# A change to a kernel

A Trainium2 kernel in Tile. Each change is traced through the code before it is run; then its result is given, and at the end why.

## The inputs

The reference program's inputs, by name, type and shape:

~~~text
x: float32 [128, 64, 128]
ctx_1024: float32 [128, 64, 128]
mask_1xS2_if1: int32 [1, 64]
L0_xattn_ln1_g: float32 [128]
L0_xattn_ln1_b: float32 [128]
L0_xattn_w_qkv: float32 [384, 128]
L0_xattn_w_prj1: float32 [128, 128]
L0_xattn_b_prj1: float32 [128]
L0_xattn_ln2_g: float32 [128]
L0_xattn_ln2_b: float32 [128]
L0_xattn_w_q: float32 [128, 128]
L0_xattn_w_kv: float32 [256, 128]
L0_xattn_w_prj2: float32 [128, 128]
L0_xattn_b_prj2: float32 [128]
L0_xattn_ln3_g: float32 [128]
L0_xattn_ln3_b: float32 [128]
L0_xattn_w_fc1: float32 [512, 128]
L0_xattn_b_fc1: float32 [512]
L0_xattn_w_fc2: float32 [128, 512]
L0_xattn_b_fc2: float32 [128]
L1_xattn_norm_w: float32 [128]
L1_xattn_Wq: float32 [128, 128]
L1_xattn_Wkv: float32 [256, 128]
L1_xattn_Wo: float32 [128, 128]
L2_xattn_Wqkv: float32 [128, 384]
L2_xattn_Wo1: float32 [128, 128]
L2_xattn_bo1: float32 [128]
L2_xattn_g1: float32 [128]
L2_xattn_b1: float32 [128]
L2_xattn_Wq: float32 [128, 128]
L2_xattn_Wk: float32 [128, 128]
L2_xattn_Wv: float32 [128, 128]
L2_xattn_Wo2: float32 [128, 128]
L2_xattn_bo2: float32 [128]
L2_xattn_g2: float32 [128]
L2_xattn_b2: float32 [128]
L2_xattn_W1: float32 [128, 512]
L2_xattn_bf1: float32 [512]
L2_xattn_W2: float32 [512, 128]
L2_xattn_bf2: float32 [128]
L2_xattn_g3: float32 [128]
L2_xattn_b3: float32 [128]
L3_xattn_Wqkv: float32 [128, 384]
L3_xattn_bqkv: float32 [384]
L3_xattn_Wos: float32 [128, 128]
L3_xattn_bos: float32 [128]
L3_xattn_Wq: float32 [128, 128]
L3_xattn_bq: float32 [128]
L3_xattn_Wkv: float32 [128, 256]
L3_xattn_bkv: float32 [256]
L3_xattn_Woc: float32 [128, 128]
L3_xattn_boc: float32 [128]
L3_xattn_W1: float32 [128, 512]
L3_xattn_b1: float32 [512]
L3_xattn_W2: float32 [512, 128]
L3_xattn_b2: float32 [128]
~~~

## The kernel

This version passes the check below. Parts that the changes do not touch are left out, as marked.

~~~python
import collections
import types
from contextlib import ExitStack
import numpy as np
import concourse.bass as bass
import concourse.tile as tile
from concourse import mybir
from concourse._compat import with_exitstack
from concourse.masks import make_identity
F32 = mybir.dt.float32
F32R = mybir.dt.float32r
BF16 = mybir.dt.bfloat16
I32 = mybir.dt.int32
AF = mybir.ActivationFunctionType
ALU = mybir.AluOpType
AX = mybir.AxisListType
PSUM = bass.MemoryType.PSUM
P = 128
SEQ = 64
HEADS = 16
HD = 8
NT = 4
GT = NT * P
GB = GT // SEQ
NU = 2
SG = GB // NU
TU = SG * SEQ
NP = HEADS // 2
NPAIR = GB // 2
NC = NP // 2
HID = 512
NC4 = HID // P
SCALE = HD ** -0.5
BIG = 2.0 ** 100
NQ = 4
NK = HEADS // NQ
QUART = P // NK
R_PAD, R_MAX = 0, 49
R_STEP = 11
R_LAST = (3 * NK - 1) * R_STEP
LAG = 3
W_COLS = {
    0: dict(wq1=(0, 128), wk1=(128, 128), wv1=(256, 128), wo1=(384, 128), wq2=(512, 128), wk2=(640, 128),
            wv2=(768, 128), wo2=(896, 128), fc2=(1024, 512)),
    1: dict(wq=(0, 128), wqr=(128, 128), wk=(256, 128), wkr=(384, 128), wv=(512, 128), wo=(640, 128)),
}
W_COLS[2] = W_COLS[3] = W_COLS[0]
W_WIDTH = 1536
W_PUT = {0: ("wq1", "wk1", "wq2", "wk2"), 1: ("wq", "wqr", "wk", "wkr")}
W_PUT[2] = W_PUT[3] = W_PUT[0]
COLS = ["L0_ln1_g", "L0_ln1_b", "L0_ln2_g", "L0_ln2_b", "L0_ln3_g", "L0_ln3_b", "L1_norm_w",
        "L2_g1", "L2_b1", "L2_g2", "L2_b2", "L3_bq1", "L3_bk1", "L3_bq2", "L3_bk2",
        "L3_bv1", "L3_bv2",
        *[f"L{n}_bf1_{c}" for n in (0, 2, 3) for c in range(NC4)]]
B_PUT = ("L3_bq1", "L3_bk1", "L3_bq2", "L3_bk2")
ROWS = ["L0_bo1", "L0_bo2", "L0_bf2", "L2_bo1", "L2_g1", "L2_b1", "L2_bo2", "L2_g2", "L2_b2", "L2_bf2",
        "L2_g3", "L2_b3", "L3_bo1", "L3_bo2", "L3_bf2"]
K_COS, K_SIN, K_CAUSAL, K_WIDTH = 0, 64, 128, 192
VO = HD + 1
VW = 16
BUFS = dict(
    m=3, s=1, w=1, st=3, mv=3, rstd=3, xn=2, hT=3, ctx=3, t=2, mx=2, d=2, mt=2, ms=2, e=4, a=2, rs=2, o=2, oT=2,
    bv=1, mask_t=1, qk=4,
    n=1, qx=3, kx=2, v=3, mr=4,
)
LAID_OUT = ("n", "qx", "kx", "v", "mr")
IN_TURN = [kind for kind in BUFS if kind != "m"]
class Buf:
    def __init__(self, kind=None):
        self.kind, self.writers, self.readers, self.users, self.t = kind, [], [], set(), None
class Part:
    def __init__(self, engine, us, run, block, form):
        self.engine, self.us, self.run, self.block, self.form = engine, us, run, block, form
        self.before, self.after = set(), []
class Plan:
    AFTER = dict(PE=0.3, DVE=0.15, ACT=0.15, POOL=0.15, SP=0.1)
    SWITCH, SAME, HURRY, HOLD_UP, DMA_LAG, KB_US, PERIOD = 0.15, 3.0, 12.0, 0.4, 2.2, 230.0, 11.0
    def __init__(self):
        self.parts, self.block = [], 0
    def add(self, engine, us, run, reads=(), writes=(), fresh=(), form=None, kb=0, hurry=False):
        p = Part(engine, us, run, self.block, form)
        p.fresh, p.kb, p.hurry = tuple(fresh), kb, hurry
        for b in reads:
            p.before.update(b.writers)
        for b in writes:
            p.before.update(b.writers, b.readers)
        for b in reads:
            b.readers.append(p)
        for b in writes:
            if b.readers:
                b.writers, b.readers = [], []
            b.writers.append(p)
        for b in (*reads, *writes):
            if b.kind:
                b.users.add(p)
        p.before.discard(p)
        for q in p.before:
            q.after.append(p)
        self.parts.append(p)
        return p
    def length(self, p):
        return p.us + (self.DMA_LAG + p.kb / self.KB_US if p.engine == "SP" else 0.0)
    def order(self):
# ... lines 104 to 109 left out
        turn = {}
# ... lines 111 to 121 left out
        turn = dict.fromkeys(turn, 0)
# ... lines 123 to 127 left out
        def begin_at(p):
            at = p.ready
            for kind, n in p.need.items():
                if p.turn.get(kind, turn.get(kind)) != turn.get(kind) or len(free[kind]) < n:
                    return None
                at = max(at, *free[kind][:n])
            return at
        while len(out) < len(self.parts):
            started, later = False, []
            for engine in list(queues):
# ... lines 138 to 177 left out
                for q in p.after:
                    q.waits -= 1
                    q.ready = max(q.ready, end + (self.AFTER[engine] if q.engine != engine or engine == "SP" else 0.0))
                    if not q.waits:
                        queues.setdefault(q.engine, []).append(q)
                out.append(p)
                started = True
            if not started:
                assert later, "the plan is stuck"
                now = min(later)
        self.span = now
        return out
@with_exitstack
def kernel_body(ctx, tc, x, ctxT, mask, w0, w1, w2, w3, f0, f2, f3, cols, rows, consts, factors, out):
    nc = tc.nc
    ng = x.shape[0] // GT
    cp = ctx.enter_context(tc.tile_pool(name="const", bufs=1))
    pools = {}
    for kind, n in BUFS.items():
        if kind in LAID_OUT:
            continue
        space = {"space": PSUM} if kind in ("m", "s", "w") else {}
        pools[kind] = ctx.enter_context(tc.tile_pool(name=f"p_{kind}", bufs=n, **space))
    def make(b, shape, dtype, name):
        b.t = pools[b.kind].tile(shape, dtype, tag=b.kind, name=name)
        return b.t
    ps = ctx.enter_context(tc.tile_pool(name="ps", bufs=1, space=PSUM))
    averages = ps.tile([P, GT], F32, tag="averages", name="averages")
    x_dram = x.rearrange("(g t p) d -> g p t d", t=NT, p=P)
    out_dram = out.rearrange("(g t p) d -> g p t d", t=NT, p=P)
    xs = [cp.tile([P, NT, P], F32, tag=f"x{g}", name=f"x{g}") for g in range(ng)]
    col_sb = cp.tile([P, len(COLS)], F32, tag="cols", name="col_sb")
    col_put = cp.tile([P, len(B_PUT)], F32, tag="col_put", name="col_put")
    row_sb = cp.tile([P, len(ROWS) * P], F32, tag="rows", name="row_sb")
    const_sb = cp.tile([P, K_WIDTH], F32, tag="consts", name="const_sb")
    mask_i = cp.tile([P, SEQ], I32, tag="mask_i", name="mask_i")
    ws = [cp.tile([P, W_WIDTH], F32, tag=f"w{i}", name=f"w{i}") for i in range(2)]
    w_put = [cp.tile([P, 4, P], F32, tag=f"wp{i}", name=f"wp{i}") for i in range(2)]
    f_high, f_low = (cp.tile([P, HID], F32R, tag=f"f_{t}", name=f"f_{t}") for t in ("high", "low"))
    ident = cp.tile([P, P], F32, tag="ident", name="ident")
    ident_b = cp.tile([P, P], BF16, tag="ident_b", name="ident_b")
    nhalf = cp.tile([P, NT], F32, tag="nhalf", name="nhalf")
    wide = cp.tile([P, BUFS["kx"] + BUFS["qx"], NQ, GT], F32, tag="wide", name="wide")
    vbds = [cp.tile([P, NPAIR, HEADS, 2, VO], F32, tag=f"v{i}", name=f"v{i}") for i in range(BUFS["v"])]
    ones = cp.tile([P, 2 * NQ * SEQ], BF16, tag="ones", name="ones")
    minus = cp.tile([P, SEQ], BF16, tag="minus", name="minus")
    minus_row = cp.tile([P, 1], F32, tag="minus_row", name="minus_row")
    mrs = [cp.tile([P, NQ, TU], BF16, tag=f"mr{i}", name=f"mr{i}") for i in range(BUFS["mr"])]
    pad = cp.tile([P, SEQ], F32, tag="pad", name="pad")
    pad_neg = cp.tile([P, SEQ], BF16, tag="pad_neg", name="pad_neg")
    self_sees = cp.tile([P, SEQ], F32, tag="self_sees", name="self_sees")
    plan = Plan()
    add = plan.add
    X = [Buf() for _ in range(ng)]
    W, WP = [Buf(), Buf()], [Buf(), Buf()]
    F, COL, COLP, CONST, MASKI, IDENT, IDENTB, PADS = (Buf() for _ in range(8))
    ROW = {name: Buf() for name in ROWS}
    MASKS = {"causal": Buf(), "self": Buf(), None: None, "cross": PADS}
    def wt(n, name):
        start, width = W_COLS[n][name]
        return ws[n % 2][:, start:start + width]
    def wp(n, name):
        return w_put[n % 2][:, W_PUT[n].index(name)]
    def load_weights(n):
        w, to = (w0, w1, w2, w3)[n], ws[n % 2]
        width, at = w.shape[1], 0
        for name, (start, cols_in) in W_COLS[n].items():
            if name.startswith("wo"):
                for h in range(2):
                    nc.sync.dma_start(
                        to[h * SEQ:(h + 1) * SEQ, start:start + P],
                        bass.AP(
                            tensor=w.tensor, offset=w.offset + at + h * P,
                            ap=[[VW * width, HEADS // 2], [width, HD], [1, P]],
                        ),
                    )
                at += 2 * P
            else:
                nc.sync.dma_start(to[:, start:start + cols_in], w[:, at:at + cols_in])
                at += cols_in
    def put_weights(n, name):
        w = wt(n, name).rearrange("p (k h d) -> p k d h", k=NK, d=HD)
        to = wp(n, name).rearrange("p (k d h) -> p k d h", k=NK, d=HD)
        if name.startswith("wq"):
            nc.vector.tensor_scalar(to, w, SCALE, None, ALU.mult)
        else:
            nc.vector.tensor_copy(to, w)
    def plan_weights(n):
        add("SP", 1.0, lambda: load_weights(n), writes=[W[n % 2]], kb=700)
        for name in W_PUT[n]:
            add("DVE", 0.3, lambda name=name: put_weights(n, name), [W[n % 2]], [WP[n % 2]])
    def put_rows(to, of, width, per_head=True):
        step = of.ap[0][0]
        for k in range(NK):
            nc.sync.dma_start(to[k * QUART:(k + 1) * QUART], bass.AP(
                tensor=of.tensor, offset=of.offset + (k * QUART * step if per_head else 0),
                ap=[[step, HD], [HD * step if per_head else 0, NQ], [1, width]],
            ))
    def plan_mlp_weights(n):
        fc = Buf("xn")
        def load():
            nc.sync.dma_start(make(fc, [P, HID], F32, "fc"), {0: f0, 2: f2, 3: f3}[n])
        def terms():
            nc.vector.tensor_copy(f_high, fc.t)
            nc.vector.tensor_tensor(f_low, fc.t, f_high.bitcast(F32), ALU.subtract)
        add("SP", 0.09, load, writes=[fc], fresh=[fc], kb=256)
        add("DVE", 1.2, terms, [fc], [F])
    def col(name):
        i = COLS.index(name)
        return col_sb[:, i:i + 1]
    def row(name):
        i = ROWS.index(name)
        return row_sb[:, i * P:(i + 1) * P].unsqueeze(1).to_broadcast([P, NT, P])
# ... lines 291 to 293 left out
    masks = {
        (name, side): cp.tile([P, SEQ], BF16, tag=f"{name}_{side}", name=f"{name}_{side}")
        for name in ("causal", "self") for side in "qk"
    }
    def plan_mask(name, sees, reads):
        mt_, pm = Buf("mask_t"), Buf("m")
        def lay_out():
            m = make(mt_, [P, 2, SEQ], F32, "mask_t")
            nc.vector.tensor_scalar(m, sees.unsqueeze(1).to_broadcast([P, 2, SEQ]), 1.0, BIG, ALU.subtract, ALU.mult)
            nc.vector.tensor_copy(masks[name, "q"], m[:, 0, :])
        def turn():
            nc.tensor.transpose(make(pm, [P, P], F32, "pm"), mt_.t.rearrange("p e k -> p (e k)"), ident)
        add("DVE", 0.5, lay_out, reads, [mt_, MASKS[name]], [mt_])
        add("PE", 0.3, turn, [mt_, IDENT], [pm], [pm])
        add("DVE", 0.3, lambda: nc.vector.tensor_copy(masks[name, "k"], pm.t[:, 0:SEQ]), [pm], [MASKS[name]])
    def lay_out_pads():
        nc.vector.tensor_copy(pad, mask_i)
        nc.vector.tensor_scalar(pad_neg, pad, 1.0, BIG, ALU.subtract, ALU.mult)
        nc.vector.tensor_mul(self_sees, causal, pad)
    def plan_normalized(g, eps, rms=False):
        xg = xs[g]
        st, mv, rstd, xn = Buf("st"), Buf("mv"), Buf("rstd"), Buf("xn")
        def stats(ts):
            if ts[0] == 0:
                make(st, [P, NT, 6], F32, "st")
            for t in ts:
                nc.vector.bn_stats(st.t[:, t, :], xg[:, t, :])
        def gathered():
            make(mv, [P, NT, 2], F32, "mv")
            for t in range(NT):
                nc.vector.bn_aggr(mv.t[:, t, :], st.t[:, t, :])
        def spread():
            r = make(rstd, [P, NT], F32, "rstd")
            if rms:
                nc.gpsimd.tensor_tensor(r, mv.t[:, :, 0], mv.t[:, :, 0], ALU.mult)
                nc.gpsimd.tensor_tensor(r, r, mv.t[:, :, 1], ALU.add)
                nc.gpsimd.tensor_scalar(r, r, eps, None, ALU.add)
            else:
                nc.gpsimd.tensor_scalar(r, mv.t[:, :, 1], eps, None, ALU.add)
            nc.gpsimd.tensor_tensor(r, r, nhalf, ALU.pow)
        def scaled(ts):
            if ts[0] == 0:
                make(xn, [P, NT, P], F32, "xn")
            for t in ts:
                r = rstd.t[:, t:t + 1]
                if rms:
                    nc.vector.tensor_scalar(xn.t[:, t, :], xg[:, t, :], r, None, ALU.mult)
                else:
                    nc.vector.tensor_scalar(xn.t[:, t, :], xg[:, t, :], mv.t[:, t, 0:1], r, ALU.subtract, ALU.mult)
# ... lines 343 to 348 left out
        return xn
    def plan_transposed(src, reads, dst, evacuate):
        pt = Buf("m")
        def turn():
            make(pt, [P, NT, P], F32, "pt")
            make(dst, [P, GT], F32, "turned")
            for t in range(NT):
                nc.tensor.transpose(pt.t[:, t, :], src()[:, t, :], ident)
        add("PE", 0.5, turn, [*reads, IDENT], [pt], [pt, dst], "full")
        add("ACT", 0.68, lambda: evacuate(dst.t, pt.t.rearrange("p t d -> p (t d)")), [pt], [dst])
    def plan_affine(g, xn, gain, bias):
        xg = xs[g]
        add("POOL", 1.28, lambda: nc.gpsimd.tensor_tensor(xg, xn.t, row(gain), ALU.mult), [xn, ROW[gain]], [X[g]])
        add("POOL", 1.28, lambda: nc.gpsimd.tensor_tensor(xg, xg, row(bias), ALU.add), [ROW[bias]], [X[g]])
    def plan_hidden(s, g, out_bias, kind="hT"):
        xg = xs[g]
        norm = s["norm"]
# ... lines 366 to 368 left out
        src, reads, xn = (lambda: xg), [X[g]], None
# ... lines 370 to 374 left out
        hT = Buf(kind)
# ... lines 376 to 380 left out
            add("POOL", 1.28, lambda: nc.gpsimd.tensor_tensor(xg, xg, row(out_bias), ALU.add), [ROW[out_bias]], [X[g]])
        return hT
    def in_sequences(a):
        return a.rearrange("p (b k) -> p b k", b=GB)
    def tokens_of(b):
        return slice(b * SEQ, (b + 1) * SEQ)
    def plan_operand(side, both, n, w, wr, src, bias=None, pad_by=None):
        a, b, r = Buf("m"), Buf("m"), Buf("t")
        to = lambda: both.t[:, side]
        def project(out, w, i, first=False):
            if first and i == 0:
                for pm in (a, b) if wr is not None else (a,):
                    make(pm, [P, GT], F32, "pm")
                if side == 0:
                    make(both, [P, 2, GT], F32, "qk")
                if wr is not None:
                    make(r, [P, GT], F32, "t")
            half = slice(i * TU, (i + 1) * TU)
            nc.tensor.matmul(out.t[:, half], w, src.t[:, half], start=True, stop=True)
        mine = Buf()
        done = lambda: both.users.add(plan.parts[-1])
        fresh = [a, *([both] if side == 0 else []), *([b, r] if wr is not None else [])]
        for i in range(2):
            add("PE", 0.48, lambda i=i: project(a, w, i, True), [src, WP[n % 2]], [a, r, both], [] if i else fresh, "full")
        if wr is not None:
            for i in range(2):
                add("PE", 0.48, lambda i=i: project(b, wr, i), [src, WP[n % 2]], [b, r], form="full")
            add("DVE", 0.7, lambda: nc.vector.tensor_tensor(
                in_sequences(to()), in_sequences(a.t), rope_cos, ALU.mult), [a, CONST], [mine])
            done()
            add("DVE", 0.7, lambda: nc.vector.tensor_tensor(
                in_sequences(r.t), in_sequences(b.t), rope_sin, ALU.mult), [b, CONST], [r])
            add("POOL", 1.28, lambda: nc.gpsimd.tensor_tensor(to(), to(), r.t, ALU.add), [r], [mine])
        elif pad_by is not None:
            add("DVE", 0.7, lambda: nc.vector.tensor_tensor(
                in_sequences(to()), in_sequences(a.t), by_seq(pad_by), ALU.mult), [a, PADS], [mine])
        elif bias is not None:
            add("ACT", 0.7, lambda: nc.scalar.activation(to(), a.t, AF.Identity, bias=bias), [a, COLP], [mine])
        else:
            add("ACT", 0.6, lambda: nc.scalar.copy(to(), a.t), [a], [mine])
        done()
        return mine
    counts = dict(kx=0, qx=0, v=0, mr=0)
    def next_of(kind):
        i = counts[kind] % BUFS[kind]
        counts[kind] += 1
        return i
    def plan_spread(both, k, q):
        kx, qx, placed = Buf("kx"), Buf("qx"), Buf()
        def place():
            i, j = next_of("kx"), BUFS["kx"] + next_of("qx")
            kx.t, qx.t = wide[:, i], wide[:, j]
            row = wide.ap[0][0]
            for h in range(NQ):
                to = bass.AP(
                    tensor=wide.tensor, offset=wide.offset + h * row + i * NQ * GT + h * GT,
                    ap=[[NQ * row, QUART], [(j - i) * NQ * GT, 2], [1, GT]],
                )
                nc.sync.dma_start(to, both.t[h::NQ])
        add("SP", 2.2, place, [k, q, both], [placed, kx, qx], [kx, qx], kb=512)
        return kx, qx
    def quarter(k, rows=QUART):
        return slice(k * QUART, k * QUART + rows)
    def mask_steps(mask, side, to, kp):
        for i in range(2):
            k = 2 * kp + i
            for c in range(2):
                out = to[c * SEQ:(c + 1) * SEQ, i]
                if mask == "cross":
                    one = quarter(k, 1)
                    keys = pad_neg[one].unsqueeze(1).to_broadcast([1, 2 * NQ, SEQ])
                    pair = (ones[one, 0:SEQ], keys) if side == 0 else (pad_neg[one], ones[one])
                else:
                    half = slice(i * SEQ, (i + 1) * SEQ)
                    m = masks[mask, "qk"[side]][half].unsqueeze(1).to_broadcast([SEQ, 2 * NQ, SEQ])
                    pair = ident_b[half, half], m
                yield out, pair[0], pair[1], True, False
    def score_steps(f, kp, to):
        if f.mask:
            yield from mask_steps(f.mask, 0, to, kp)
        for t in range(2):
            for i in range(2):
                k = 2 * kp + i
                for c in range(2):
                    tokens = tokens_of(SG * f.u + 2 * t + c)
                    yield (to[c * SEQ:(c + 1) * SEQ, i, t], f.both.t[quarter(k), 1, tokens],
                           f.kx.t[quarter(k), :, tokens], not f.mask, t == 1 or not f.mask)
# ... lines 468 to 483 left out
    def plan_pair(new, old):
        for step in range(2):
# ... lines 486 to 526 left out
                add("DVE", 1.25, lambda sc=sc, kn=kn: nc.vector.tensor_reduce(
                    new.mx.t[:, :, 2 * kn:2 * kn + 2].rearrange("p t k h -> p k t h"), sc.t, AX.X, ALU.max
                ), [sc], [new.mx], hurry=True)
            if old:
                plan.block = old.block
                add("ACT", 1.02, lambda sw=sw, ko=ko: nc.scalar.activation(
                    old.es[ko].t.rearrange("p i h n q -> p (i h n q)"), sw.t.rearrange("p i h n q -> p (i h n q)"), AF.Exp
                ), [sw], [old.es[ko]], hurry=True)
        if new:
            plan.block = new.block
            plan_maxima(new)
        if old:
            plan.block = old.block
            plan_averages(old)
    def plan_maxima(f):
        d, mt, pmx, ms = Buf("d"), Buf("mt"), Buf("m"), Buf("ms")
        def split():
            make(mt, [P, NU, NK, 3, NQ], BF16, "mt")
            make(d, [P, NU, NK, NQ], F32, "d")
            to = [mt.t[:, :, :, i] for i in range(3)]
            nc.gpsimd.tensor_copy(to[0], f.mx.t)
            nc.gpsimd.tensor_tensor(d.t, f.mx.t, to[0], ALU.subtract)
            nc.gpsimd.tensor_copy(to[1], d.t)
            nc.gpsimd.tensor_tensor(to[2], d.t, to[1], ALU.subtract)
        def turn():
            make(pmx, [3 * HEADS, NU, P], BF16, "pmx")
            make(ms, [3 * HEADS, TU], BF16, "ms")
            for t in range(NU):
                nc.tensor.transpose(pmx.t[:, t, :], mt.t[:, t].rearrange("p k i h -> p (k i h)"), ident_b)
        def place():
            f.mr.t = mrs[next_of("mr")]
            nc.sync.dma_start(f.mr.t[0:R_LAST + 1:R_STEP], ms.t)
        add("POOL", 1.1, split, [f.mx], [mt, d], [mt, d])
        add("PE", 0.15, turn, [mt, IDENTB], [pmx], [pmx, ms], "maxima")
        add("ACT", 0.37, lambda: nc.scalar.copy(ms.t, pmx.t.rearrange("p t q -> p (t q)")), [pmx], [ms])
        add("SP", 0.7, place, [ms], [f.mr], [f.mr], kb=60)
    def plan_averages(f):
        av, a, at, rs = Buf("n"), Buf("a"), Buf("m"), Buf("rs")
        def average(part):
            if part[0] == 0:
                make(a, [P, GT], F32, "a")
            for i in part:
                for h in range(2):
                    for j in range(4):
                        n = 4 * i + j
                        v = n % 2 * NP + n // 2 % NC * 2 + n // 2 // NC
                        k = n // NQ
                        nc.tensor.matmul(
                            averages[j * 32:j * 32 + 2 * VO, (2 * i + h) * SEQ:(2 * i + h + 1) * SEQ],
                            f.vbd.t[:, 2 * f.u + h, v].rearrange("p c d -> p (c d)"), f.es[k // 2].t[:, k % 2, h, n % NQ],
                            start=True, stop=True,
                        )
        def turn():
            make(at, [P, NQ, P], F32, "at")
            make(rs, [P, 2, HEADS], F32, "rs")
            if f.u == 0:
                make(f.o, [P, NT, HEADS, HD], F32, "o")
            for i in range(NQ):
                nc.tensor.transpose(at.t[:, i], a.t[:, i * P:(i + 1) * P], ident)
        def divide(c):
            by_head = at.t.rearrange("p i (j w) -> p (i j) w", j=4)
            nc.vector.reciprocal(rs.t[:, c], by_head[:, :, c * VO + HD])
            nc.vector.tensor_tensor(
                f.o.t[:, 2 * f.u + c], by_head[:, :, c * VO:c * VO + HD],
                rs.t[:, c].unsqueeze(2).to_broadcast([P, HEADS, HD]), ALU.mult,
            )
        for part in ((0, 1), (2, 3)):
            add("PE", 0.48, lambda part=part: average(part), [*f.es, f.vbd], [av, a], [av, a] if part[0] == 0 else [],
                "averages")
        add("ACT", 0.6, lambda: nc.scalar.copy(a.t, averages), [av], [a])
        add("PE", 0.46, turn, [a, IDENT], [at, f.halves], [at, rs, *([f.o] if f.u == 0 else [])], "full")
        for c in range(2):
            add("DVE", 0.52, lambda c=c: divide(c), [at], [f.o, rs])
        if f.u == NU - 1:
            plan_out(f.s, f.g, f.o)
    def plan_values(s, src):
        pv, vbd = Buf("m"), Buf("v")
        wv = wt(s["layer"], s["wv"])
        def project(part):
            if part[0] == 0:
                make(pv, [P, NPAIR, HEADS, HD], F32, "pv")
                vbd.t = vbds[next_of("v")]
            for i in part:
                u, h = divmod(i, 2)
                for c in range(2):
                    nc.tensor.matmul(
                        pv.t[c * SEQ:(c + 1) * SEQ, i].rearrange("p n d -> p (n d)"),
                        src.t[:, tokens_of(SG * u + 2 * c + h)], wv, start=True, stop=True,
                    )
        def place(c):
            half = slice(c * SEQ, (c + 1) * SEQ)
            nc.scalar.copy(vbd.t[half, :, :, c, 0:HD], pv.t[half])
        for part in ((0, 1), (2, 3)):
            add("PE", 0.44, lambda part=part: project(part), [src, W[s["layer"] % 2]], [pv, vbd],
                [pv, vbd] if part[0] == 0 else [], "columns")
        for c in range(2):
            add("ACT", 0.62, lambda c=c: place(c), [pv], [vbd])
        return vbd
    def plan_close(s, g, po):
        def close():
            nc.vector.tensor_tensor(xs[g], po.t, xs[g], ALU.add)
        add("DVE", 0.7, close, [po], [X[g]])
        if s.get("last"):
            add("SP", 0.09, lambda: nc.sync.dma_start(out_dram[g], xs[g]), [X[g]], kb=256)
    def plan_out(s, g, o):
        oT, po = Buf("oT"), Buf("m")
        wo = wt(s["layer"], s["wo"])
        plan_transposed(lambda: o.t.rearrange("p t n d -> p t (n d)"), [o], oT, lambda to, pt: nc.scalar.copy(to, pt))
        def project(ts):
            if ts[0] == 0:
                make(po, [P, NT, P], F32, "po")
            for t in ts:
                nc.tensor.matmul(po.t[:, t, :], oT.t[:, t * P:(t + 1) * P], wo, start=True, stop=True)
        for ts in ((0, 1), (2, 3)):
            add("PE", 0.48, lambda ts=ts: project(ts), [oT, W[s["layer"] % 2]], [po], [po] if ts[0] == 0 else [], "full")
        plan_close(s, g, po)
    def plan_value_bias(i):
        bv, pb = Buf("bv"), Buf("m")
        def spread():
            nc.vector.tensor_copy(make(bv, [P, P], F32, "bv"), col(f"L3_bv{i}").to_broadcast([P, P]))
        def fold():
            b = ROWS.index(f"L3_bo{i}") * P
            nc.vector.tensor_tensor(row_sb[:, b:b + P], row_sb[:, b:b + P], pb.t, ALU.add)
        add("DVE", 0.3, spread, [COL], [bv], [bv])
        add("PE", 0.5, lambda: nc.tensor.matmul(
            make(pb, [P, P], F32, "pb"), bv.t, wt(3, f"wo{i}"), start=True, stop=True), [bv, W[1]], [pb], [pb], "full")
        add("DVE", 0.4, fold, [pb], [ROW[f"L3_bo{i}"]])
    def plan_attention(s, g):
        n, src = s["layer"], None
        if s["cross"]:
            src = Buf("ctx")
            add("SP", 0.09, lambda: nc.sync.dma_start(
                make(src, [P, GT], F32, "ctx"), ctxT[:, g * GT:(g + 1) * GT]), writes=[src], fresh=[src], kb=256)
        hT = plan_hidden(s, g, s.get("bo"))
        src = src or hT
        turned = lambda name: wp(n, s[name]) if name in s else None
        bias = lambda name: col_put[:, B_PUT.index(s[name]):B_PUT.index(s[name]) + 1] if name in s else None
        o, halves, both = Buf("o"), Buf(), Buf("qk")
        k = plan_operand(0, both, n, wp(n, s["wk"]), turned("wkr"), src, bias("bk"), pad if s["mask"] == "cross" else None)
        q = plan_operand(1, both, n, wp(n, s["wq"]), turned("wqr"), hT, bias("bq"))
        kx, qx = plan_spread(both, k, q)
        vbd = plan_values(s, src)
        block = plan.block
        given = [MASKS[s["mask"]], IDENTB] if s["mask"] else []
        for u in range(NU):
            f = types.SimpleNamespace(
                s=s, g=g, u=u, block=block, mask=s["mask"], both=both, kx=kx, qx=qx, vbd=vbd, o=o, halves=halves,
                given=[k, q, *given], mx=Buf("mx"), mr=Buf("mr"), es=[Buf("e"), Buf("e")],
            )
            halves_on.append(f)
            plan_pair(f, halves_on.popleft() if len(halves_on) > LAG else None)
    halves_on = collections.deque()
    def finish_attention():
        while halves_on:
            plan_pair(None, halves_on.popleft())
    def plan_mlp(s, g):
        n = s["layer"]
        hT = plan_hidden(s, g, s["bf2"], "t")
        high, low, po = Buf("hT"), Buf("ctx"), Buf("m")
        fc2 = wt(n, "fc2")
        def terms():
            make(high, [P, GT], F32R, "high")
            make(low, [P, GT], F32R, "low")
            nc.vector.tensor_copy(high.t, hT.t)
            nc.vector.tensor_tensor(low.t, hT.t, high.t.bitcast(F32), ALU.subtract)
        add("DVE", 1.3, terms, [hT], [high, low], [high, low])
        hs, parts = [Buf("e"), Buf("e")], []
        for i, h in enumerate(hs):
            pm = Buf("sw"[i])
            def first(i=i, pm=pm, h=h):
                make(pm, [P, 2, GT], F32, "pm")
                make(h, [P, 2, GT], F32, "h")
                for c in range(2):
                    at = (2 * i + c) * P
                    for j, (f, b) in enumerate(((f_low, high), (f_high, low), (f_high, high))):
                        nc.tensor.matmul(pm.t[:, c], f[:, at:at + P], b.t, start=j == 0, stop=j == 2)
            add("PE", 1.42, first, [high, low, F], [pm, h], [pm, h], "full")
            for c in range(2):
                parts.append(Buf())
                add("ACT", 0.7, lambda i=i, c=c, pm=pm, h=h: nc.scalar.activation(
                    h.t[:, c], pm.t[:, c], s["act"], bias=col(f"L{n}_bf1_{2 * i + c}")), [pm], [parts[-1]])
                h.users.add(plan.parts[-1])
        def second(k):
            if k == 0:
                make(po, [P, NT, P], F32, "po")
            for t in range(NT):
                nc.tensor.matmul(
                    po.t[:, t, :], hs[k // 2].t[:, k % 2, t * P:(t + 1) * P], fc2[:, k * P:(k + 1) * P],
                    start=k == t == 0, stop=k == NC4 - 1 and t == NT - 1,
                )
        for k in range(NC4):
            add("PE", 0.92, lambda k=k: second(k), [parts[k], W[n % 2]], [po], [po] if k == 0 else [], "full")
            hs[k // 2].users.add(plan.parts[-1])
        def close():
            nc.vector.tensor_tensor(xs[g], po.t, xs[g], ALU.add)
        add("DVE", 0.7, close, [po], [X[g]])
        if s.get("last"):
            add("SP", 0.09, lambda: nc.sync.dma_start(out_dram[g], xs[g]), [X[g]], kb=256)
    first = dict(wq="wq1", wk="wk1", wv="wv1", wo="wo1", cross=False)
    second = dict(wq="wq2", wk="wk2", wv="wv2", wo="wo2", cross=True)
    stages = [
        dict(layer=0, **first, norm="ln", eps=1e-5, g="L0_ln1_g", b="L0_ln1_b", mask="causal", bo="L0_bo1"),
        dict(layer=0, **second, norm="ln", eps=1e-5, g="L0_ln2_g", b="L0_ln2_b", mask=None, bo="L0_bo2"),
        dict(layer=0, act=AF.Gelu, norm="ln", eps=1e-5, g="L0_ln3_g", b="L0_ln3_b", bf2="L0_bf2", last=False),
        dict(layer=1, wq="wq", wqr="wqr", wk="wk", wkr="wkr", wv="wv", wo="wo", cross=True, rope=True,
             norm="rms", eps=1e-6, g="L1_norm_w", mask=None),
        dict(layer=2, **first, norm=None, mask="self", bo="L2_bo1"),
        dict(layer=2, **second, norm="post", eps=1e-5, g="L2_g1", b="L2_b1", mask="cross", bo="L2_bo2"),
        dict(layer=2, act=AF.Gelu, norm="post", eps=1e-5, g="L2_g2", b="L2_b2", bf2="L2_bf2", last=False),
        dict(layer=3, **first, norm="post_ln", post_eps=1e-6, eps=1e-6, g="L2_g3", b="L2_b3", mask=None,
             bq="L3_bq1", bk="L3_bk1", bo="L3_bo1"),
        dict(layer=3, **second, norm="ln", eps=1e-6, mask=None,
             bq="L3_bq2", bk="L3_bk2", bo="L3_bo2"),
        dict(layer=3, act=AF.Gelu_apprx_tanh, norm="ln", eps=1e-6, bf2="L3_bf2", last=True),
    ]
    stages = stages[STAGES]
    stages[-1]["last"] = True
    make_identity(nc, ident)
    nc.gpsimd.memset(nhalf, -0.5)
    nc.vector.tensor_copy(ident_b, ident)
    nc.gpsimd.memset(ones, 1.0)
    for m in mrs:
        nc.gpsimd.memset(m, 0.0)
    nc.vector.memset(averages, 0.0)
    for i in range(BUFS["kx"] + BUFS["qx"]):
        (nc.gpsimd if i % 2 else nc.vector).memset(wide[:, i], 0.0)
    for v in vbds:
        nc.gpsimd.memset(v, 0.0)
        for c in range(2):
            nc.gpsimd.memset(v[c * SEQ:(c + 1) * SEQ, :, :, c, HD:VO], 1.0)
    plan.block = -2
    add("SP", 0.09, lambda: nc.sync.dma_start(xs[0], x_dram[0]), writes=[X[0]], kb=256)
    add("SP", 0.09, lambda: nc.sync.dma_start(col_sb, cols), writes=[COL], kb=60)
    plan_weights(stages[0]["layer"])
    plan.block = -1
    nc.vector.tensor_reduce(minus_row, ident[:, 0:R_LAST + 1:R_STEP], AX.X, ALU.add)
    nc.vector.tensor_scalar(minus, minus_row.to_broadcast([P, SEQ]), -1.0, None, ALU.mult)
    def load_constants():
        nc.sync.dma_start(const_sb[:, K_CAUSAL:], consts[:, K_CAUSAL:K_WIDTH])
        put_rows(const_sb[:, K_COS:K_CAUSAL], consts[:, K_COS:K_CAUSAL], K_CAUSAL, False)
        nc.sync.dma_start(mask_i, mask.to_broadcast([P, SEQ]))
        i = COLS.index(B_PUT[0])
        put_rows(col_put, cols[:, i:i + len(B_PUT)], len(B_PUT))
    def scale_bias():
        for i in (0, 2):
            nc.vector.tensor_scalar(col_put[:, i:i + 1], col_put[:, i:i + 1], SCALE, None, ALU.mult)
    add("SP", 0.5, load_constants, writes=[CONST, MASKI, COLP], kb=200)
    add("DVE", 0.4, scale_bias, [COLP], [COLP])
    plan_mask("causal", causal, [CONST])
    plan.block = 1
    add("SP", 0.09, lambda: nc.sync.dma_start(row_sb, rows.to_broadcast([P, len(ROWS) * P])), writes=list(ROW.values()), kb=960)
    plan.block = 6
    add("DVE", 0.6, lay_out_pads, [CONST, MASKI], [PADS])
    plan_mask("self", self_sees, [PADS])
    block = 1
    for n, s in enumerate(stages):
        if n and stages[n - 1]["layer"] != s["layer"]:
            plan.block = block - 6
            plan_weights(s["layer"])
        if s["layer"] == 3 and "act" not in s and not s["cross"]:
            plan.block = block - 2
            for i in (1, 2):
                plan_value_bias(i)
        if "act" in s:
            finish_attention()
            plan.block = block - 3
            plan_mlp_weights(s["layer"])
        for g in range(ng):
            if n == 0 and g:
                plan.block = block - 2
                add("SP", 0.09, lambda g=g: nc.sync.dma_start(xs[g], x_dram[g]), writes=[X[g]], kb=256)
            plan.block = block
            (plan_mlp if "act" in s else plan_attention)(s, g)
            block += 1
    finish_attention()
    for p in plan.order():
        p.run()
STAGES = slice(None)
def _tail(a):
    return a.reshape(NC4, P, -1).transpose(1, 0, 2).reshape(P, -1)
def _turned(w):
    return w.reshape(HEADS, 2, HD // 2, -1)[:, ::-1].reshape(P, -1)
def _by_half(w):
    out = np.zeros((NU, NC, 2, VW, w.shape[1]), w.dtype)
    out[:, :, :, :HD] = w.reshape(NU, NC, 2, HD, -1)
    return out.reshape(NU, P, -1).transpose(1, 0, 2).reshape(P, -1)
def _by_head_of_pair():
    return np.arange(P).reshape(2, NC, 2, HD).transpose(2, 1, 0, 3).reshape(-1)
def _constants():
    f = np.float32
    half = HD // 2
# ... lines 818 to 822 left out
    causal = np.tile(np.tril(np.ones((SEQ, SEQ), f)), (2, 1))
    spread = np.zeros((P, NU, 2 * NC, VW), f)
# ... lines 825 to 828 left out
def _factors():
    one, minus_one = 0x3F80, 0xBF80
    keys = np.zeros((P, 2, TU), np.uint16)
    for e in range(2):
        keys[R_MAX + 3 * e:R_MAX + 3 * e + 3, e] = minus_one
    queries = np.zeros((P, TU), np.uint16)
    queries[R_PAD] = one
    return np.ascontiguousarray(np.concatenate([keys.reshape(P, -1), queries], axis=1)).view(np.float32)
def _arrays(inputs):
    a = {k: np.asarray(v) for k, v in inputs.items()}
    L = [{k[len(f"L{n}_xattn_"):]: v for k, v in a.items() if k.startswith(f"L{n}_xattn_")} for n in range(4)]
    cat = lambda *parts: np.ascontiguousarray(np.concatenate(parts, axis=1))
    wv = lambda w: w[:, _by_head_of_pair()]
    wo = _by_half
# ... lines 843 to 877 left out
def _program(arrays):
    import concourse.bacc as bacc
    nc = bacc.Bacc("TRN2", target_bir_lowering=False, num_devices=1)
    args = [
        nc.dram_tensor(f"in_{k}_dram", v.shape, mybir.dt.from_np(v.dtype), kind="ExternalInput").ap()
        for k, v in arrays.items()
    ]
    args.append(nc.dram_tensor("out_0_dram", arrays["x"].shape, F32, kind="ExternalOutput").ap())
    with tile.TileContext(nc) as tc, tc.manual_schedule():
        kernel_body(tc, *args)
    return nc
def kernel(**inputs):
    from concourse.bass_utils import run_bass_kernel_spmd as run
    arrays = _arrays(inputs)
    nc = _program(arrays)
    r = run(nc, [{f"in_{k}_dram": v for k, v in arrays.items()}], core_ids=[0])
    return r.results[0]["out_0_dram"].reshape(inputs["x"].shape)
~~~

## The check

Each version is built for the chip and then run in the instruction-level simulator with its race detector on. The run must end, and the outputs must be finite and agree with the reference within bounds. A version can fail by a data race, a semaphore race, a deadlock, NaN or inf, wrong values, a read of memory that it has not written, or a refusal by the build. The simulator fills memory that was never written with NaN and refuses most reads of bytes that still belong to an earlier tile. Tile gives a tile its slot at its first write; tiles of one tag take their slots in the order in which the code first writes them, while other ready work may be reordered; a deadlock over slots is found when the kernel is built. The race detector takes semaphore waits and drains, with what follows from them, as order. Queue order serves between TensorE's matmuls and transposes, except in the row-tile case below; on another engine it does not order a compute instruction's write after an earlier compute instruction's read, whatever the distance. It also counts as data races, when nothing orders them, two engines on one PSUM bank and 32-partition quadrant, reads included; two matmuls from different row tiles of one tiling mode into one bank and quadrant; and two Pool instructions in which different Q7 cores both read or both write the same 16 partitions, the cores being counted from each operand's start partition. A wait on an engine's compute instruction covers its earlier compute instructions. Most reads of SBUF or PSUM bytes last written under another tensor's name are refused, padding included.

## Change 1, to the kernel above

~~~diff
--- before.py
+++ after.py
@@ -56,14 +56,15 @@
 ROWS = ["L0_bo1", "L0_bo2", "L0_bf2", "L2_bo1", "L2_g1", "L2_b1", "L2_bo2", "L2_g2", "L2_b2", "L2_bf2",
         "L2_g3", "L2_b3", "L3_bo1", "L3_bo2", "L3_bf2"]
 K_COS, K_SIN, K_CAUSAL, K_WIDTH = 0, 64, 128, 192
-VO = HD + 1
+VO = 32
+SUM_STEP = 16
 VW = 16
 BUFS = dict(
-    m=3, s=1, w=1, st=3, mv=3, rstd=3, xn=2, hT=3, ctx=3, t=2, mx=2, d=2, mt=2, ms=2, e=4, a=2, rs=2, o=2, oT=2,
-    bv=1, mask_t=1, qk=4,
-    n=1, qx=3, kx=2, v=3, mr=4,
+    m=4, s=1, w=1, st=3, mv=3, rstd=3, xn=2, hT=3, ctx=3, t=2, mx=2, d=2, mt=2, ms=2, e=4, a=2, sums=2, oT=2,
+    bv=1, mask_t=1, qk=5,
+    rates=1, qx=3, kx=2, v=2, mr=4,
 )
-LAID_OUT = ("n", "qx", "kx", "v", "mr")
+LAID_OUT = ("rates", "qx", "kx", "v", "mr")
 IN_TURN = [kind for kind in BUFS if kind != "m"]
 class Buf:
     def __init__(self, kind=None):
@@ -201,12 +202,11 @@
     def make(b, shape, dtype, name):
         b.t = pools[b.kind].tile(shape, dtype, tag=b.kind, name=name)
         return b.t
-    ps = ctx.enter_context(tc.tile_pool(name="ps", bufs=1, space=PSUM))
-    averages = ps.tile([P, GT], F32, tag="averages", name="averages")
     x_dram = x.rearrange("(g t p) d -> g p t d", t=NT, p=P)
     out_dram = out.rearrange("(g t p) d -> g p t d", t=NT, p=P)
     xs = [cp.tile([P, NT, P], F32, tag=f"x{g}", name=f"x{g}") for g in range(ng)]
     col_sb = cp.tile([P, len(COLS)], F32, tag="cols", name="col_sb")
+    col_bv = cp.tile([P, 2], F32, tag="col_bv", name="col_bv")
     col_put = cp.tile([P, len(B_PUT)], F32, tag="col_put", name="col_put")
     row_sb = cp.tile([P, len(ROWS) * P], F32, tag="rows", name="row_sb")
     const_sb = cp.tile([P, K_WIDTH], F32, tag="consts", name="const_sb")
@@ -218,7 +218,8 @@
     ident_b = cp.tile([P, P], BF16, tag="ident_b", name="ident_b")
     nhalf = cp.tile([P, NT], F32, tag="nhalf", name="nhalf")
     wide = cp.tile([P, BUFS["kx"] + BUFS["qx"], NQ, GT], F32, tag="wide", name="wide")
-    vbds = [cp.tile([P, NPAIR, HEADS, 2, VO], F32, tag=f"v{i}", name=f"v{i}") for i in range(BUFS["v"])]
+    vbds = [cp.tile([P, NPAIR, HEADS, VO], F32, tag=f"v{i}", name=f"v{i}") for i in range(BUFS["v"])]
+    all_rates = [cp.tile([P, NQ, NU, P], F32, tag=f"rates{i}", name=f"rates{i}") for i in range(BUFS["rates"])]
     ones = cp.tile([P, 2 * NQ * SEQ], BF16, tag="ones", name="ones")
     minus = cp.tile([P, SEQ], BF16, tag="minus", name="minus")
     minus_row = cp.tile([P, 1], F32, tag="minus_row", name="minus_row")
@@ -243,12 +244,12 @@
         width, at = w.shape[1], 0
         for name, (start, cols_in) in W_COLS[n].items():
             if name.startswith("wo"):
-                for h in range(2):
+                for i in range(NQ):
                     nc.sync.dma_start(
-                        to[h * SEQ:(h + 1) * SEQ, start:start + P],
+                        to[i::NQ, start:start + P],
                         bass.AP(
-                            tensor=w.tensor, offset=w.offset + at + h * P,
-                            ap=[[VW * width, HEADS // 2], [width, HD], [1, P]],
+                            tensor=w.tensor, offset=w.offset + at + i // 2 * P + i % 2 * NQ * VW * width,
+                            ap=[[VW * width, NQ], [width, HD], [1, P]],
                         ),
                     )
                 at += 2 * P
@@ -420,7 +421,7 @@
             add("ACT", 0.6, lambda: nc.scalar.copy(to(), a.t), [a], [mine])
         done()
         return mine
-    counts = dict(kx=0, qx=0, v=0, mr=0)
+    counts = dict(rates=0, kx=0, qx=0, v=0, mr=0)
     def next_of(kind):
         i = counts[kind] % BUFS[kind]
         counts[kind] += 1
@@ -561,44 +562,57 @@
         add("ACT", 0.37, lambda: nc.scalar.copy(ms.t, pmx.t.rearrange("p t q -> p (t q)")), [pmx], [ms])
         add("SP", 0.7, place, [ms], [f.mr], [f.mr], kb=60)
     def plan_averages(f):
-        av, a, at, rs = Buf("n"), Buf("a"), Buf("m"), Buf("rs")
+        av = Buf("m")
+        a = f.a
         def average(part):
             if part[0] == 0:
-                make(a, [P, GT], F32, "a")
+                make(av, [P, NQ, P], F32, "av")
+                if f.u == 0:
+                    make(a, [P, NQ, NU, P], F32, "a")
             for i in part:
                 for h in range(2):
-                    for j in range(4):
-                        n = 4 * i + j
+                    for j in range(NQ):
+                        n = NQ * i + j
                         v = n % 2 * NP + n // 2 % NC * 2 + n // 2 // NC
-                        k = n // NQ
                         nc.tensor.matmul(
-                            averages[j * 32:j * 32 + 2 * VO, (2 * i + h) * SEQ:(2 * i + h + 1) * SEQ],
-                            f.vbd.t[:, 2 * f.u + h, v].rearrange("p c d -> p (c d)"), f.es[k // 2].t[:, k % 2, h, n % NQ],
-                            start=True, stop=True,
+                            av.t[j * VO:(j + 1) * VO, i, h * SEQ:(h + 1) * SEQ],
+                            f.vbd.t[:, 2 * f.u + h, v], f.es[i // 2].t[:, i % 2, h, j], start=True, stop=True,
                         )
-        def turn():
-            make(at, [P, NQ, P], F32, "at")
-            make(rs, [P, 2, HEADS], F32, "rs")
-            if f.u == 0:
-                make(f.o, [P, NT, HEADS, HD], F32, "o")
-            for i in range(NQ):
-                nc.tensor.transpose(at.t[:, i], a.t[:, i * P:(i + 1) * P], ident)
-        def divide(c):
-            by_head = at.t.rearrange("p i (j w) -> p (i j) w", j=4)
-            nc.vector.reciprocal(rs.t[:, c], by_head[:, :, c * VO + HD])
-            nc.vector.tensor_tensor(
-                f.o.t[:, 2 * f.u + c], by_head[:, :, c * VO:c * VO + HD],
-                rs.t[:, c].unsqueeze(2).to_broadcast([P, HEADS, HD]), ALU.mult,
-            )
         for part in ((0, 1), (2, 3)):
-            add("PE", 0.48, lambda part=part: average(part), [*f.es, f.vbd], [av, a], [av, a] if part[0] == 0 else [],
-                "averages")
-        add("ACT", 0.6, lambda: nc.scalar.copy(a.t, averages), [av], [a])
-        add("PE", 0.46, turn, [a, IDENT], [at, f.halves], [at, rs, *([f.o] if f.u == 0 else [])], "full")
-        for c in range(2):
-            add("DVE", 0.52, lambda c=c: divide(c), [at], [f.o, rs])
+            add("PE", 0.48, lambda part=part: average(part), [*f.es, f.vbd], [av, a],
+                [av, *([a] if f.u == 0 else [])] if part[0] == 0 else [], "averages")
+        add("ACT", 0.6, lambda: nc.scalar.copy(a.t[:, :, f.u], av.t), [av], [a])
         if f.u == NU - 1:
-            plan_out(f.s, f.g, f.o)
+            plan_out(f.s, f.g, a)
+    def plan_divided(a):
+        oT, sums, rates, inverse, divided = Buf("oT"), Buf("sums"), Buf("rates"), Buf(), Buf()
+        rows = lambda t: t.rearrange("p i u t -> p (i u t)")
+        def gather():
+            nc.sync.dma_start(make(sums, [P, GT // HD], F32, "sums"), rows(a.t)[2::SUM_STEP])
+        def scatter():
+            nc.sync.dma_start(rows(a.t)[2::SUM_STEP], sums.t)
+        def spread():
+            rates.t = all_rates[next_of("rates")]
+            for c in range(2):
+                nc.sync.dma_start(
+                    rows(rates.t)[c::4], rows(a.t)[2 + c * SUM_STEP::VO].unsqueeze(1).to_broadcast([NQ, HD, NQ * TU]))
+        def divide(u):
+            nc.gpsimd.tensor_tensor(a.t[:, :, u], a.t[:, :, u], rates.t[:, :, u], ALU.mult)
+        def place():
+            make(oT, [P, 2, TU], F32, "oT")
+            for c in range(2):
+                nc.sync.dma_start(oT.t[:, c], a.t[c::4].rearrange("p i u t -> p i (u t)"))
+        def add_a(*args, **kw):
+            add(*args, **kw)
+            a.users.add(plan.parts[-1])
+        add("SP", 0.7, gather, [a], [sums], [sums], kb=32)
+        add("DVE", 0.55, lambda: nc.vector.reciprocal(sums.t, sums.t), [sums], [sums])
+        add_a("SP", 0.7, scatter, [sums], [inverse], kb=32)
+        add_a("SP", 1.3, spread, [inverse], [rates], [rates], kb=256)
+        for u in range(NU):
+            add_a("POOL", 1.28, lambda u=u: divide(u), [rates], [divided])
+        add_a("SP", 1.3, place, [divided], [oT], [oT], kb=256)
+        return oT
     def plan_values(s, src):
         pv, vbd = Buf("m"), Buf("v")
         wv = wt(s["layer"], s["wv"])
@@ -615,7 +629,7 @@
                     )
         def place(c):
             half = slice(c * SEQ, (c + 1) * SEQ)
-            nc.scalar.copy(vbd.t[half, :, :, c, 0:HD], pv.t[half])
+            nc.scalar.copy(vbd.t[half, :, :, c::4], pv.t[half])
         for part in ((0, 1), (2, 3)):
             add("PE", 0.44, lambda part=part: project(part), [src, W[s["layer"] % 2]], [pv, vbd],
                 [pv, vbd] if part[0] == 0 else [], "columns")
@@ -628,26 +642,26 @@
         add("DVE", 0.7, close, [po], [X[g]])
         if s.get("last"):
             add("SP", 0.09, lambda: nc.sync.dma_start(out_dram[g], xs[g]), [X[g]], kb=256)
-    def plan_out(s, g, o):
-        oT, po = Buf("oT"), Buf("m")
+    def plan_out(s, g, a):
+        oT, po = plan_divided(a), Buf("m")
         wo = wt(s["layer"], s["wo"])
-        plan_transposed(lambda: o.t.rearrange("p t n d -> p t (n d)"), [o], oT, lambda to, pt: nc.scalar.copy(to, pt))
         def project(ts):
             if ts[0] == 0:
                 make(po, [P, NT, P], F32, "po")
             for t in ts:
-                nc.tensor.matmul(po.t[:, t, :], oT.t[:, t * P:(t + 1) * P], wo, start=True, stop=True)
+                u, c = divmod(t, 2)
+                nc.tensor.matmul(po.t[:, t, :], oT.t[:, c, u * P:(u + 1) * P], wo, start=True, stop=True)
         for ts in ((0, 1), (2, 3)):
             add("PE", 0.48, lambda ts=ts: project(ts), [oT, W[s["layer"] % 2]], [po], [po] if ts[0] == 0 else [], "full")
         plan_close(s, g, po)
     def plan_value_bias(i):
         bv, pb = Buf("bv"), Buf("m")
         def spread():
-            nc.vector.tensor_copy(make(bv, [P, P], F32, "bv"), col(f"L3_bv{i}").to_broadcast([P, P]))
+            nc.vector.tensor_copy(make(bv, [P, P], F32, "bv"), col_bv[:, i - 1:i].to_broadcast([P, P]))
         def fold():
             b = ROWS.index(f"L3_bo{i}") * P
             nc.vector.tensor_tensor(row_sb[:, b:b + P], row_sb[:, b:b + P], pb.t, ALU.add)
-        add("DVE", 0.3, spread, [COL], [bv], [bv])
+        add("DVE", 0.3, spread, [COLP], [bv], [bv])
         add("PE", 0.5, lambda: nc.tensor.matmul(
             make(pb, [P, P], F32, "pb"), bv.t, wt(3, f"wo{i}"), start=True, stop=True), [bv, W[1]], [pb], [pb], "full")
         add("DVE", 0.4, fold, [pb], [ROW[f"L3_bo{i}"]])
@@ -661,7 +675,7 @@
         src = src or hT
         turned = lambda name: wp(n, s[name]) if name in s else None
         bias = lambda name: col_put[:, B_PUT.index(s[name]):B_PUT.index(s[name]) + 1] if name in s else None
-        o, halves, both = Buf("o"), Buf(), Buf("qk")
+        a, both = Buf("a"), Buf("qk")
         k = plan_operand(0, both, n, wp(n, s["wk"]), turned("wkr"), src, bias("bk"), pad if s["mask"] == "cross" else None)
         q = plan_operand(1, both, n, wp(n, s["wq"]), turned("wqr"), hT, bias("bq"))
         kx, qx = plan_spread(both, k, q)
@@ -670,7 +684,7 @@
         given = [MASKS[s["mask"]], IDENTB] if s["mask"] else []
         for u in range(NU):
             f = types.SimpleNamespace(
-                s=s, g=g, u=u, block=block, mask=s["mask"], both=both, kx=kx, qx=qx, vbd=vbd, o=o, halves=halves,
+                s=s, g=g, u=u, block=block, mask=s["mask"], both=both, kx=kx, qx=qx, vbd=vbd, a=a,
                 given=[k, q, *given], mx=Buf("mx"), mr=Buf("mr"), es=[Buf("e"), Buf("e")],
             )
             halves_on.append(f)
@@ -745,15 +759,14 @@
     nc.gpsimd.memset(nhalf, -0.5)
     nc.vector.tensor_copy(ident_b, ident)
     nc.gpsimd.memset(ones, 1.0)
-    for m in mrs:
+    for m in (*mrs, *all_rates):
         nc.gpsimd.memset(m, 0.0)
-    nc.vector.memset(averages, 0.0)
     for i in range(BUFS["kx"] + BUFS["qx"]):
         (nc.gpsimd if i % 2 else nc.vector).memset(wide[:, i], 0.0)
     for v in vbds:
         nc.gpsimd.memset(v, 0.0)
         for c in range(2):
-            nc.gpsimd.memset(v[c * SEQ:(c + 1) * SEQ, :, :, c, HD:VO], 1.0)
+            nc.gpsimd.memset(v[c * SEQ:(c + 1) * SEQ, :, :, 2 + c * SUM_STEP:3 + c * SUM_STEP], 1.0)
     plan.block = -2
     add("SP", 0.09, lambda: nc.sync.dma_start(xs[0], x_dram[0]), writes=[X[0]], kb=256)
     add("SP", 0.09, lambda: nc.sync.dma_start(col_sb, cols), writes=[COL], kb=60)
@@ -767,6 +780,9 @@
         nc.sync.dma_start(mask_i, mask.to_broadcast([P, SEQ]))
         i = COLS.index(B_PUT[0])
         put_rows(col_put, cols[:, i:i + len(B_PUT)], len(B_PUT))
+        i = COLS.index("L3_bv1")
+        for k in range(NQ):
+            nc.sync.dma_start(col_bv[k::NQ], cols[k * QUART:(k + 1) * QUART, i:i + 2])
     def scale_bias():
         for i in (0, 2):
             nc.vector.tensor_scalar(col_put[:, i:i + 1], col_put[:, i:i + 1], SCALE, None, ALU.mult)
~~~

### Trace

1. The hunks in order.
 - Constants: `VO` 9→32, `SUM_STEP = 16`. `m` 3→4, `qk` 4→5, `v` 3→2; `rs`, `o`, `n` leave; `sums=2`, `rates=1` come.
 - The one-bank `averages` tile goes; `col_bv` [128,2] comes.
 - `vbds` become [128,4,16,32]; `all_rates` [128,4,2,128].
 - `load_weights`: `wo` by four DMAs into partitions `i::NQ`.
 - `counts`: key `rates`.
 - `plan_averages`: output in an `m` bank, copied into `a` [128,4,2,128]; transposes and DVE divide leave.
 - `plan_divided`: gather, reciprocal, scatter, spread, Pool multiply, place.
 - `plan_values`: columns `c::4`.
 - `plan_out`: `oT` [128,2,256]. `plan_value_bias`: `col_bv`, `COLP`.
 - `plan_attention`: `a` replaces `o, halves`.
 - Memsets: `all_rates` joins, `averages` leaves, ones move. `load_constants` fills `col_bv`.

2. PSUM space. `m` tiles are at most [128,512] F32, 2 KiB, one bank each: 4 banks. The `s` and `w` tiles seen in `plan_mlp` are [P,2,GT] F32, two banks each. 4+2+2 = 8; before it was 3+2+2+1. It fits exactly.

3. SBUF space. Growth: `vbds` 16384−13824, `all_rates` +4096, `a` +4096, `qk` +4096, `o` −4096, small ones; about 11 KiB. The total depends on `ng` and is not formed here.

4. `vbd` columns. `vbd.t[half, :, :, c::4]` takes columns 0,4..28 for c=0 and 1,5..29 for c=1: eight each, matching pv's [64,4,16,8]. Ones stand at `2 + c * SUM_STEP` = 2 and 18, both 2 mod 4, so values never overwrite them. Everything else is zero from the full memset. The ones for c=1 start at partition 64, so different Q7 cores write bytes the full memset wrote. Is that ordered? The writes overlap within one tile, so Tile's WAW tracking adds a wait on the first memset, as its automatic semaphores are meant to do.

5. The average matmuls. Output is `av.t[j * VO:(j + 1) * VO, i, h * SEQ:(h + 1) * SEQ]`: partitions 0, 32, 64, 96, 32 rows each; stationary [128,32], moving [128,64]. First trip i=0,h=0,j=0: n=0, v=0. Middle i=2,h=1,j=1: n=9, v=1·8+(4%4)·2+1=9. Last n=15: v=8+(7%4)·2+1=15. The moving operand changes from `k // 2, k % 2, n % NQ` with k=n//4=i to `i // 2, i % 2, j`, the same. K is 128, so there are no different row tiles. Each matmul has start=True and none accumulates, so clearing the bank-quadrant bits, as the Trainium skill's PSUM page describes, harms nothing. All 128 partitions × 512 columns are written, so the copy meets no unwritten bytes; the removed memset served only the old gaps.

6. Meaning of `a`. Partition 32j+4d+c holds head 4i+j, dimension d, key half c; partitions 32j+2 and 32j+18 hold the sums for c=0 and 1. `a.t[:, :, f.u]` is [128,4,128], like `av.t`. `make(a)` is run at u=0 only; the u=1 average depends on the copy for u=0 through `a.writers`, so the tile exists.

7. Gather and scatter. `rows(a.t)[2::SUM_STEP]` names partitions 2,18,...,114: 8×1024 = 8192 elements; `sums` is 128×64 = 8192. Row r goes to partitions 16r..16r+15 and returns by the same map. Does either side step partitions in a later dim, which the skill's DMA page warns against? As written, both patterns have partitions in dim 0 alone with a contiguous row after it. The strided partition start is on DMAs only; no compute operand uses it. The differing shapes carry equal counts; that the builder takes such a pair is supported by `f.mr.t[0:R_LAST + 1:R_STEP]` ([12,4,256]) from `ms.t` ([48,256]), though with other factors. A small doubt stays.

8. Spread. For c=1 the source is partitions 18,50,82,114, broadcast to [4,8,1024]; the destination is partitions 1,5,...,125, 32×1024. Index 8j+d lands on 32j+4d+1, and its source is 32j+18: the right sum. c=0 likewise. Rates partitions 2 and 3 mod 4 stay at the initial zero, so `divide` reads no unwritten byte and turns reciprocal rows to finite zeros.

9. Is the chain ordered? In the plan: gather reads `a` (all copies before it), reciprocal follows by `sums`, scatter by `sums`, spread by `inverse`, divides by `rates`, place by `divided`. So emission is in true data order. Scatter, spread and place are DMAs on one queue, which gives no completion order; Tile sees them through accesses to the same tiles `a`, `sums`, `rates` and waits on semaphores. `add_a` adds each hidden user to `a.users`, so the slot is not given up before place. `rates=1` is held by spread and both divides as users.

10. Pool. Both divides start at partition 0 for all operands, all in SBUF, so each core keeps its 16 partitions. u=0 and u=1 touch disjoint columns. Legal and without a core clash.

11. Place and projection. Source `a.t[c::4]` viewed as [32,4,256] goes to [128,256]: partition (8j+d)·4+i = 32j+4d+i. `wo`: destination row 4r+i with r=8j+d; source half `i // 2`, row (4·(i%2)+j)·16+d. `_by_half` puts head 8·half+m at row 16m+d, so the head is 8(i//2)+4(i%2)+j = 4i+j. i=3,j=3: half 1, m=7, head 15, top row 119 of 128. They match, and four DMAs cover all partitions. Token tile t: u,c=divmod(t,2); values for half c come from sequence 4u+2c+h, so tile 2u+c, offset 64h+q. t=3 gives u=1,c=1: right.

12. Value bias. `col_bv[k::NQ]` takes rows 32k+8j+d = (4k+j)·8+d to partition 32j+4d+k: the order of `wo`. It is loaded in the part that writes COLP; `spread` now reads `[COLP]`. L3_bv2 follows L3_bv1 in `COLS`. The column layout itself is set in `_arrays`, partly left out; natural head order is what the old product with the natural `wo` rows needed.

13. Can `v=2` lock the plan? With LAG 3, new half (g,0) meets old half (g−2,1). `plan_values(g)` then needs a slot held until the averages of (g−2,1). Those averages need `es` and vbd(g−2). The scores of g, which `plan_pair` (partly left out) may pair with the old half, use kx and `both`, not vbd(g). So values(g) waits without anyone waiting back. pv's `m` slot comes in the same `fresh` list as vbd. The two `a` slots are freed by place, which asks for `oT`, freed by older projections. No cycle in the printed lines.

14. Leftovers. The `rows` of `plan_divided` shadows only inside it; `halves` and `f.o` have no printed use left; `plan_transposed` stays defined for the hidden layers. The count check of `IN_TURN` includes the new kinds.

15. Weighing. No fault is established. The riskiest new access is the spread's read of sums rewritten by scatter on the same queue; it closes on `[inverse]` for emission and Tile's tracking of `a` for the wait. Remaining doubt lies in the differently shaped DMAs and the unformed SBUF total. The forecast is a pass.

Verdict before the run: it passes the check (chance of passing: 77 in 100).

### Result

The version passed the check. It also gave the right result on a Trainium2 chip.

## Why change 1 passed

A near version read memory that it had not written, or went out of bounds:

~~~text
RuntimeError: Attempt to read data for sbuf tensor rates_1128 (id: 151) accessed memory that's partially uninitialized
~~~

From that version to this one:

~~~diff
--- before.py
+++ after.py
@@ -61,9 +61,9 @@
 VW = 16
 BUFS = dict(
-    m=4, s=1, w=1, st=3, mv=3, rstd=3, xn=2, hT=3, ctx=3, t=2, mx=2, d=2, mt=2, ms=2, e=4, a=2, sums=2, rates=1, oT=2,
+    m=4, s=1, w=1, st=3, mv=3, rstd=3, xn=2, hT=3, ctx=3, t=2, mx=2, d=2, mt=2, ms=2, e=4, a=2, sums=2, oT=2,
     bv=1, mask_t=1, qk=5,
-    qx=3, kx=2, v=2, mr=4,
+    rates=1, qx=3, kx=2, v=2, mr=4,
 )
-LAID_OUT = ("qx", "kx", "v", "mr")
+LAID_OUT = ("rates", "qx", "kx", "v", "mr")
 IN_TURN = [kind for kind in BUFS if kind != "m"]
 class Buf:
@@ -220,4 +220,5 @@
     wide = cp.tile([P, BUFS["kx"] + BUFS["qx"], NQ, GT], F32, tag="wide", name="wide")
     vbds = [cp.tile([P, NPAIR, HEADS, VO], F32, tag=f"v{i}", name=f"v{i}") for i in range(BUFS["v"])]
+    all_rates = [cp.tile([P, NQ, NU, P], F32, tag=f"rates{i}", name=f"rates{i}") for i in range(BUFS["rates"])]
     ones = cp.tile([P, 2 * NQ * SEQ], BF16, tag="ones", name="ones")
     minus = cp.tile([P, SEQ], BF16, tag="minus", name="minus")
@@ -421,5 +422,5 @@
         done()
         return mine
-    counts = dict(kx=0, qx=0, v=0, mr=0)
+    counts = dict(rates=0, kx=0, qx=0, v=0, mr=0)
     def next_of(kind):
         i = counts[kind] % BUFS[kind]
@@ -592,5 +593,5 @@
             nc.sync.dma_start(rows(a.t)[2::SUM_STEP], sums.t)
         def spread():
-            make(rates, [P, NQ, NU, P], F32, "rates")
+            rates.t = all_rates[next_of("rates")]
             for c in range(2):
                 nc.sync.dma_start(
@@ -759,5 +760,5 @@
     nc.vector.tensor_copy(ident_b, ident)
     nc.gpsimd.memset(ones, 1.0)
-    for m in mrs:
+    for m in (*mrs, *all_rates):
         nc.gpsimd.memset(m, 0.0)
     for i in range(BUFS["kx"] + BUFS["qx"]):
~~~

The easiest place to break was `divide`. It multiplies `a.t[:, :, u]` by `rates.t[:, :, u]` over all 128 partitions, but `spread` fills only `rows(rates.t)[c::4]` for c = 0 and 1. That is 32 + 32 = 64 partitions; those at 2 and 3 mod 4 get nothing from it.

Here `rates.t = all_rates[next_of("rates")]` is a fixed tile, and `for m in (*mrs, *all_rates):` zeroes it whole beforehand. No printed line writes the other 64 partitions afterwards, so they stay zero under the same name.

The near version took `make(rates, [P, NQ, NU, P], F32, "rates")` from a pool, with no memset. Its message names `rates_1128` as partially uninitialized. The stopped read is likely the Pool multiply, the only printed reader of that tile. The deciding rule, that unwritten memory may as a rule not be read, comes from the check and the message.

The products in those 64 partitions are never used by `place`, which takes `a.t[c::4]` for c = 0 and 1. By the printed lines the near fault would therefore not have spoiled values on a chip (not run).

The data order holds too: `[inverse]` puts `spread` after `scatter`, and Tile adds the waits through the shared tiles.

The trace in hindsight. The forecast was right. Step 8 decided it: it found that `rates` partitions 2 and 3 mod 4 keep "the initial zero", so `divide` reads no unwritten byte. That is what the near run turns on, although step 15 ranked the reread after `scatter` as riskier.



Step 14's "count check of `IN_TURN`" is a guess: only the list is printed, not its use. Steps 9 and 13 lean on the partly left-out `order` for slots, and step 13 also on `plan_pair`. Step 12 leans on `_arrays` for column order.

The result settles the open doubts: the DMAs with differing shapes build, the SBUF total fits, two `v` buffers do not stick the plan, and the values agree, also on the chip.

To carry over. When strided DMAs fill only some partitions of a tile that a compute instruction then reads whole, check who writes the remaining partitions under that tile's name; a tile taken afresh from a pool needs its own write, while a fixed tile zeroed once keeps it.
